# A change to a kernel

A Trainium2 kernel in raw Bass. Each change is traced through the code before it is run; then its result is given, and at the end why.

## The inputs

From the reference program:

~~~python
kernel_name = 'mk_conv_attn_hybrid_d2_conv_nchw512_r4_dbc99f'
~~~

The reference program's inputs, by name, type and shape:

~~~text
x: float32 [16, 128, 28, 28]
L0_conv_dw_w: float32 [128, 1, 3, 3]
L0_conv_dw_b: float32 [128]
L0_conv_bn1_g: float32 [128]
L0_conv_bn1_b: float32 [128]
L0_conv_bn1_m: float32 [128]
L0_conv_bn1_v: float32 [128]
L0_conv_pw_w: float32 [128, 128, 1, 1]
L0_conv_pw_b: float32 [128]
L0_conv_bn2_g: float32 [128]
L0_conv_bn2_b: float32 [128]
L0_conv_bn2_m: float32 [128]
L0_conv_bn2_v: float32 [128]
L1_attn_Wq: float32 [128, 128]
L1_attn_Wk: float32 [128, 128]
L1_attn_Wv: float32 [128, 128]
L1_ffn_Wr: float32 [128, 8]
L1_ffn_W1: float32 [8, 128, 512]
L1_ffn_b1: float32 [8, 512]
L1_ffn_W2: float32 [8, 512, 128]
L1_ffn_b2: float32 [8, 128]
~~~

## The kernel

This version passes the check below. Parts that the changes do not touch are left out, as marked.

~~~python
from contextlib import ExitStack
import concourse.bass as bass
from concourse import mybir
F32 = mybir.dt.float32
F16 = mybir.dt.float16
BF16 = mybir.dt.bfloat16
I32 = mybir.dt.int32
U32 = mybir.dt.uint32
ALU = mybir.AluOpType
ACT = mybir.ActivationFunctionType
AX = mybir.AxisListType
P = 128
IMAGES, SIDE = 16, 28
L = SIDE * SIDE
HALF = L // 2
TOKENS = IMAGES * L
TT, NT = 112, 7
# ... lines 18 to 23 left out
E, HID = 8, 512
FC = HID // P
WSCALE = 64.0
# ... lines 27 to 34 left out
BANK = 512
DEEP = 4
EARLY_IMAGES = 13
EARLY = -(-(2 * EARLY_IMAGES * L - E * (TILE - 1)) // TILE)
LATE = TILES - EARLY
HELD = IMAGES - 2
AHEAD = 4
HELD_AT = (0, 12)
LATE_TABLES_AT = 26
PADS_AT = 44
# ... lines 45 to 57 stand in the diff
    xs16 = nc.dram_tensor("dispatched_rows", (XROWS, ROW), F16, kind="Internal").ap()
    xs = xs16.bitcast(U32)
    ys = nc.dram_tensor("expert_rows", (2 * TOKENS, P), F32, kind="Internal").ap()
    x_img = a["x"].rearrange("b c h w -> b c (h w)")
    out_img = out.rearrange("b c h w -> b c (h w)")
    with ExitStack() as ctx:
        def sb(name, shape, dt):
            return ctx.enter_context(nc.sbuf_tensor(name, shape, dt))
        def sem(name):
            return ctx.enter_context(nc.semaphore(name))
        psum = [ctx.enter_context(nc.psum_tensor(f"pair_{n}", [P, 2 * BANK], F32)) for n in "abcd"]
        pa, pb, pc, pd = psum
# ... lines 70 to 72 left out
        before = sb("before", [P, P], BF16)
# ... lines 74 to 77 left out
        chan = sb("chan", [P, 10], F32)
        dw_w = sb("dw_w", [P, TAPS], F32)
        dw64 = sb("dw64", [P, TAPS], F32)
        tap_diag = sb("tap_diag", [P, 2, TAPS, P], F16)
        bn = sb("bn", [P, 2, 8], F32)
        wr = sb("wr", [P, E], F32)
        wr_c = sb("wr_c", [P, E], F32)
# ... lines 85 to 92 stand in the diff
        two_rows = sb("two_rows", [P, P], F16)
        xb_x1 = sb("xb_x1", [P, 4 * L], F32)
        xb = xb_x1[:, 0:2 * L].rearrange("p (u l) -> p u l", u=2)
        x1 = xb_x1[:, 2 * L:4 * L].rearrange("p (u l) -> p u l", u=2)
        xn64 = sb("xn64", [P, L], F32)
        padx = sb("padx", [P, 2, 2, PAD, PAD], F16)
        h1 = sb("h1", [P, L], F32)
        h2 = sb("h2", [P, L], F32)
# ... lines 101 to 104 left out
        ln = sb("ln", [TT, 5, 2 * NT], F32)
# ... lines 106 to 108 left out
        rstd = sb("rstd", [P, NORMS], F32)
        shift = sb("shift", [P, NORMS], F32)
        xn = sb("xn", [TT, NT, P], F32)
        xt = sb("xt", [P, L], F32)
        xf = sb("xf", [TT, NT, P], F32)
        sq = sb("sq", [P, L], BF16)
        sk = sb("sk", [P, L], BF16)
        sv = sb("sv", [TT, NT * P], BF16)
        seen_g = sb("seen_g", [P, NT * (L + TT)], BF16)
# ... lines 118 to 123 stand in the diff
        rs = sb("rs", [TT, 12, NT], F32)
        chosen = sb("chosen", [TT, (NT + 1) * E], BF16)
        base = sb("base", [P, E], F32)
        descend = sb("descend", [P, E], F32)
        token = sb("token", [TT, NT], F32)
        tcount = sb("tcount", [P, E, MAXT], F32)
        tsmall = sb("tsmall", [P, 9, E], F32)
# ... lines 131 to 144 left out
        g = seen_g[:, 0:4 * FC * TILE].bitcast(F32).rearrange("p (u f k) -> p u f k", u=2, f=FC)
        ghl = xb_x1[:, 0:2 * FC * TILE].bitcast(F16).rearrange("p (u h k) -> p u h k", u=2, h=2)
        y = xb_x1[:, 2 * FC * TILE:2 * FC * TILE + DEEP * 2 * P].rearrange("p (u s c) -> p u s c", u=DEEP, s=2)
# ... lines 148 to 152 left out
        w1_place = w1[:, :, :].rearrange("p n c -> p (n c)").bitcast(F32)
        w2_place = w2[:, :, :].rearrange("p n c -> p (n c)").bitcast(F32)
        yl = w1_place[0:TT, 0:4 * NT * P].rearrange("p (u t k d) -> p u t k d", u=2, t=NT, k=2)
        ysum = w2_place[0:TT, 0:2 * NT * P].rearrange("p (u t d) -> p u t d", u=2, t=NT)
        o = w2_place[:, 2 * NT * P:2 * NT * P + 2 * L].rearrange("p (u l) -> p u l", u=2)
        S = {n: sem(n) for n in (
            "w_loaded", "pool_const", "w_turned", "w_copied", "consts_ready", "bn_var", "bn_root",
            "dve_taps", "taps_ready", "dve_set", "b2_split", "b2_moved",
            "x_loaded_0", "x_loaded_1", "again_0", "again_1", "gstat_ready", "gmean_ready", "gvar_ready", "xn_ready", "xhi_ready", "xlo_ready", "conv_ready",
            "h1_ready", "pwm_ready", "pw_ready", "h2_ready", "x1_ready",
            "stats1_ready", "stats2_ready", "var_ready", "root_ready", "norm_ready",
            "t1_ready", "xn1_ready", "xnt_ready", "xt_ready",
# ... lines 165 to 171 stand in the diff
            "h_ready", "g_ready", "g_hi_ready", "ghl_ready", "arg_ready", "tanh_ready", "gate_ready",
            "dest_ready", "y_ready", "y_copied", "stored_0", "stored_1", "stored_2", "stored_3",
            "yl_loaded_0", "yl_loaded_1", "ysum_ready", "yt_ready", "o_ready", "out_0", "out_1",
        )}
        block = ctx.enter_context(nc.Block())
        PAIRS = IMAGES // 2
        def some(value):
            return not (isinstance(value, int) and value <= 0)
        class Step:
            def __init__(self, k, j, u, held=False):
                self.k, self.j, self.u, self.held = k, j, u, held
            def image(self, d):
                if isinstance(self.k, int) and not 0 <= self.k - d < IMAGES:
                    return None
                if isinstance(self.k, int) and self.held != (d == 4 and self.k - d >= HELD):
                    return None
                return self.k - d, self.j + (self.u - d) // 2, (self.u - d) % 2
            def normed(self):
                return self.image(0) or self.image(2) or self.image(4)
        def held_step(i):
            return Step(i + 4, (i + 4) // 2, i % 2, held=True)
        def steps(eng, body, end=STEPS):
            for k in range(LOOP_FROM):
                body(Step(k, k // 2, k % 2))
            with eng.Fori(LOOP_FROM // 2, LOOP_TO // 2) as j:
                body(Step(2 * j, j, 0))
# ... lines 198 to 203 stand in the diff
            return nc.values_load_multi_w_load_instructions(
                entries[0:1, bass.ds(t, count)], engines=[engine], min_val=0, max_val=most,
                skip_runtime_bounds_check_because="VectorE has bounded every entry of the tables")[1]
        def batch_of(t):
            return t // DEEP, t // DEEP % 2
        @block.sync
        def _(sp):
# ... lines 211 to 214 left out
                sp.dma_start(w_raw[:, 3, :], a["L0_conv_pw_w"].rearrange("o c h w -> o (c h w)")).then_inc(S["w_loaded"], 16)
                sp.dma_start(dw_w[:, :], a["L0_conv_dw_w"].rearrange("c k h w -> c (k h w)")).then_inc(S["w_loaded"], 16)
                for n, name in list(enumerate(CHANNEL_PARAMETERS))[:5]:
                    sp.dma_start(chan[:, n:n + 1], a["L0_conv_" + name].rearrange("(c k) -> c k", k=1)).then_inc(S["w_loaded"], 16)
                sp.dma_start(wr[:, :], a["L1_ffn_Wr"]).then_inc(S["w_loaded"], 16)
                sp.dma_start(b2_raw[:, :], a["L1_ffn_b2"].rearrange("(k e) d -> k (e d)", k=1)).then_inc(S["w_loaded"], 16)
# ... lines 221 to 226 stand in the diff
                r0 = E * REGION + n * TILE
# ... lines 228 to 243 stand in the diff
                    sp.dma_start(t2_all[:, bass.ds(i * L, L)], t2[:, u, :]).then_inc(S[f"t2_kept_{u}"], 16)
                    if not isinstance(i, int) or i + 2 < IMAGES:
                        sp.dma_start(x1[:, u, :], x_img[bass.ds(i + 2, 1)].rearrange("a c l -> c (a l)")).then_inc(S[f"again_{u}"], 16)
                if step.image(0) and (not isinstance(step.k, int) or step.k + 2 < IMAGES):
                    i, _, u = step.image(0)
                    sp.wait_ge(S["xn_ready"], i + 1)
                    sp.dma_start(xb[:, u, :], x_img[bass.ds(i + 2, 1)].rearrange("a c l -> c (a l)")).then_inc(S[f"x_loaded_{u}"], 16)
# ... lines 251 to 258 left out
            def load_tile(t):
                q, half = batch_of(t)
                slot = t % DEEP
                if some(2 * (t - DEEP + 1)):
                    sp.wait_ge(S["h_ready"], 2 * (t - DEEP + 1))
                sp.dma_start_transpose(xrt[:, slot, :, :], xs16[bass.ds(tiles_at[t], TILE), 0:2 * P]).then_inc(S[f"xrt_loaded_{slot}"], 16)
                if slot == 0 and some(q - 1):
                    sp.wait_ge(S["dest_ready"], q - 1)
                sp.dma_start(fld[:, half, slot, :, :], xs16[bass.ds(tiles_at[t], TILE), 2 * P:ROW].bitcast(F32).rearrange("(s p) c -> p s c", p=P)).then_inc(S[f"fields_{half}"], 16)
            def place_pads():
                sp.wait_ge(S["tables_late"], 1)
                pads_at = table(mybir.EngineType.SP, pad_at, 0, E, XROWS - TILE)
                for e in range(E):
                    sp.dma_start(xs[bass.ds(pads_at[e], TILE), :].rearrange("(s p) c -> p s c", p=P), pad_rows[:, :, :].bitcast(U32)).then_inc(S["padded"], 16)
# ... lines 273 to 279 left out
            for t in range(AHEAD, TILES):
                if t == PADS_AT:
                    place_pads()
                if t == EARLY:
                    sp.wait_ge(S["sent_0"], 16 * 2 * NT * PAIRS)
                    sp.wait_ge(S["sent_1"], 16 * 2 * NT * PAIRS)
# ... lines 286 to 289 left out
            for u in range(DEEP):
                if some(32 * ((TILES - u + DEEP - 1) // DEEP)):
                    sp.wait_ge(S[f"stored_{u}"], 32 * ((TILES - u + DEEP - 1) // DEEP))
            y_img = ys.rearrange("(b p r) d -> b p (r d)", b=IMAGES, p=TT)
            def load_y(i, j, u):
                if some(i - 1):
                    sp.wait_ge(S["ysum_ready"], i - 1)
                sp.dma_start(yl[:, u, :, :, :].rearrange("p t k d -> p (t k d)"),
                             y_img[bass.ds(i, 1)].rearrange("a p r -> p (a r)")).then_inc(S[f"yl_loaded_{u}"], 16)
# ... lines 299 to 304 left out
        def _(pool):
# ... lines 306 to 319 left out
            const(G.memset(avg_all[:], 1.0 / P))
# ... lines 321 to 350 left out
            def gate(name, value):
                pool.wait_ge(S[name], value)
                pool.sem_inc(S["gates"], 1)
            rows_end = pool.to_reg(XROWS - 1)
            table_end = pool.to_reg(2 * TOKENS - 1)
            def body(step):
                if step.image(0):
                    i, _, u = step.image(0)
                    gate("xhi_ready", i + 1)
                    G.tensor_tensor(padx[:, 1, u, 1:1 + SIDE, 1:1 + SIDE], xn64[:, :].rearrange("p (h w) -> p h w", w=SIDE),
                                    padx[:, 0, u, 1:1 + SIDE, 1:1 + SIDE], ALU.subtract).then_inc(S["xlo_ready"], 1)
                if not step.image(4):
                    return
                i, j, u = step.image(4)
# ... lines 365 to 367 left out
            def low_rows(i, u):
                pool.wait_ge(S["hi_ready"], i + 1)
                G.tensor_tensor(rows[:, u, :, P:2 * P], xf[:, :, :], rows[:, u, :, 0:P], ALU.subtract).then_inc(S["lo_ready"], 1)
                gate("lo_ready", i + 1)
                gate("rows_ready", i + 1)
            def send_rows(u, t):
                for k in range(2):
                    pool.indirect_dma_start(
                        xs, bass.IndirectOffsetOnAxis(ap=pos[:, u, t, k:k + 1].bitcast(U32), axis=0),
                        rows[:, u, t, :].bitcast(U32), None, bounds_check=rows_end, oob_is_err=False).then_inc(S[f"sent_{u}"], 16)
            steps(pool, body)
            def store_tile(t):
# ... lines 380 to 382 left out
                for s in range(2):
                    pool.indirect_dma_start(
                        ys, bass.IndirectOffsetOnAxis(ap=dest[:, half, slot, s:s + 1].bitcast(U32), axis=0),
                        y[:, slot, s, :], None, bounds_check=table_end, oob_is_err=False).then_inc(S[f"stored_{slot}"], 16)
            for t in range(TILES):
                for i in range(HELD, IMAGES):
# ... lines 389 to 395 left out
        def _(pe):
            T = nc.tensor
            pe.wait_ge(S["pool_const"], POOL_CONSTS)
            pe.wait_ge(S["w_loaded"], 16 * W_LOADS)
            for n in range(4):
                last = T.transpose(pa[:, n * P:(n + 1) * P], w_raw[:, n, :], ident[:])
            last.then_inc(S["w_turned"], 1)
            T.matmul(pc[:, 0:E], avg_all[:], wr[:], start=True, stop=True).then_inc(S["w_turned"], 1)
            pe.wait_ge(S["w_copied"], 2)
            def group_mean(i):
                if some(i - 2):
# ... lines 407 to 412 stand in the diff
                        pe.wait_ge(S["h2_ready"], i)
                    pe.wait_ge(S["taps_ready"], 1)
                    pe.wait_ge(S["xhi_ready"], i + 1)
                    pe.wait_ge(S["xlo_ready"], i + 1)
                for p in range(first, end):
                    tap, h = p // 2, p % 2
                    ky, kx = tap // 3, tap % 3
                    for m, (wp, xp) in enumerate(((0, 0), (0, 1), (1, 0))):
                        last = T.matmul(pa[:, h * BANK:h * BANK + HALF], tap_diag[:, wp, tap, :],
# ... lines 422 to 425 left out
            def pointwise(i):
                pe.wait_ge(S["pwm_ready"], i + 1)
                pe.wait_ge(S["h1_ready"], i + 1)
                for h in range(2):
                    last = T.matmul(pa[:, h * BANK:h * BANK + HALF], pw_masked[:], h1[:, h * HALF:(h + 1) * HALF], start=True, stop=True)
                last.then_inc(S["pw_ready"], 1)
            def turn_x1(i, u):
                if some(NT * i - 1):
                    pe.wait_ge(S["seen_ready"], NT * i - 1)
                if some(i):
                    pe.wait_ge(S["xt_ready"], i)
                pe.wait_ge(S["x1_ready"], i + 1)
                for t in range(NT):
                    last = T.transpose(pb[0:TT, t * P:(t + 1) * P], x1[:, u, t * TT:(t + 1) * TT], ident[:])
                last.then_inc(S["t1_ready"], 1)
            def turn_xn(i):
                pe.wait_ge(S["xn1_ready"], i + 1)
                for t in range(NT):
                    last = T.transpose(pb[:, t * P:t * P + TT], xn[:, t, :], ident[0:TT, 0:TT])
                last.then_inc(S["xnt_ready"], 1)
            def project(i, w, ready):
                for c0, c1 in ((0, BANK), (BANK, L)):
                    last = T.matmul(pc[:, c0:c1], w_t[:, w, :], xt[:, c0:c1], start=True, stop=True)
                last.then_inc(S[ready], 1)
            def queries(step, i):
                if some(i):
# ... lines 452 to 457 stand in the diff
                pe.wait_ge(S["sq_ready"], i + 1)
                project(i, 1, "k_ready")
            def values(i):
                for t in range(NT):
                    last = T.matmul(pb[0:TT, t * P:(t + 1) * P], xt[:, t * TT:(t + 1) * TT], w_t[:, 2, :], start=True, stop=True)
                last.then_inc(S["v_ready"], 1)
            def scores(i, ts):
                for t in ts:
                    width = L - t * TT
                    if t == 0:
                        pe.wait_ge(S["sk_ready"], i + 1)
                        if some(i - 1):
# ... lines 470 to 474 left out
                    pair = (pd, pb)[t % 2]
                    for c0 in range(0, width, BANK):
                        c1 = min(c0 + BANK, width)
                        last = T.matmul(pair[0:TT, c0:c1], sk[:, t * TT:(t + 1) * TT], sq[:, t * TT + c0:t * TT + c1], start=True, stop=True)
                    last.then_inc(S["score_ready"], 1)
            def attend(step, i):
                pe.wait_ge(S["tri_ready"], i + 1)
                pe.wait_ge(S["sv_ready"], i + 1)
# ... lines 483 to 488 stand in the diff
                        l0 = max(t * TT, h * HALF)
                        last = T.matmul(pc[:, h * BANK + l0 - h * HALF:h * BANK + HALF], sv[:, t * P:(t + 1) * P],
                                        seen[:, t * L + l0:t * L + (h + 1) * HALF], start=(t == 0), stop=(t == tiles[-1]))
                last.then_inc(S["att_ready"], 1)
            def turn_t2(i, u):
                scored = min(i + 2, IMAGES) if isinstance(i, int) else i + 2
                pe.wait_ge(S["seen_ready"], NT * scored)
                if some(i):
                    pe.wait_ge(S["rank_read"], i)
                pe.wait_ge(S["t2_ready"], i + 1)
                for t in range(NT):
                    T.transpose(pd[0:TT, t * P:(t + 1) * P], t2[:, u, t * TT:(t + 1) * TT], ident[:])
                for t in range(NT):
                    last = T.matmul(pd[0:TT, LOGITS + t * E:LOGITS + (t + 1) * E], t2[:, u, t * TT:(t + 1) * TT], wr_c[:], start=True, stop=True)
                last.then_inc(S["t2t_ready"], 1)
            def rank(i, pair):
                pe.wait_ge(S["xn2_ready"], i + 1)
                pe.wait_ge(S["chosen_ready"], i + 1)
                T.matmul(pair[:, 0:(NT + 1) * E], before[0:TT, :], chosen[:, :], start=True, stop=False)
                for t in range(NT):
                    n_after = NT - t
                    last = T.matmul(pair[:, (t + 1) * E:(NT + 1) * E].rearrange("p (t e) -> p t e", e=E), ones[0:TT, :],
                                    chosen[:, t * E:(t + 1) * E].rearrange("p (k e) -> p k e", k=1).broadcast_to([TT, n_after, E]),
                                    start=False, stop=(t == NT - 1))
                last.then_inc(S["rank_ready"], 1)
            def body(step):
# ... lines 515 to 520 stand in the diff
                    conv(cnv[0], cnv[2], 0, 1)
                if att:
                    scores(att[0], (3,))
                if cnv:
                    conv(cnv[0], cnv[2], 1, 2)
                if att:
                    scores(att[0], (4,))
# ... lines 528 to 551 left out
                if moe:
                    rank(moe[0], pd)
            steps(pe, body)
            def held_t2(i):
                pe.wait_ge(S["h2_ready"], IMAGES)
# ... lines 557 to 559 left out
                for t in range(NT):
                    T.transpose(pa[0:TT, t * P:(t + 1) * P], t2[:, i % 2, t * TT:(t + 1) * TT], ident[:])
                for t in range(NT):
                    last = T.matmul(pa[0:TT, LOGITS + t * E:LOGITS + (t + 1) * E], t2[:, i % 2, t * TT:(t + 1) * TT], wr_c[:], start=True, stop=True)
# ... lines 564 to 566 left out
            pe.wait_ge(S["w_lo_ready"], 2 * E)
            pe.wait_ge(S["rank_read"], HELD)
            def hidden(t):
                w0 = experts[t] * HID
                hp, slot = (pb, pc)[t % 2], t % DEEP
                if some(2 * (t - 1)):
                    pe.wait_ge(S["g_ready"], 2 * (t - 1))
                pe.wait_ge(S[f"xrt_loaded_{slot}"], 16 * (t // DEEP) + 16)
                for f in range(FC):
                    for m, (wp, xp) in enumerate(((0, 0), (0, 1), (1, 0))):
                        last = T.matmul(hp[:, f * TILE:(f + 1) * TILE], w1[:, wp, bass.ds(w0 + f * P, P)],
# ... lines 578 to 580 left out
            def output(t):
                w0, c0 = experts[t] * HID, experts[t] * P
                if some(t - 1):
                    pe.wait_ge(S["y_copied"], t - 1)
                pe.wait_ge(S["ghl_ready"], 2 * t + 2)
                for s in range(2):
                    b0 = (t % 2) * BANK + s * P
                    dst = pd[:, b0:b0 + P]
                    T.matmul(dst, two_rows[:], b2[:, bass.ds(c0, P)], start=True, stop=False)
                    for f in range(FC):
                        for m, (wp, gp) in enumerate(((0, 0), (1, 0), (0, 1))):
                            last = T.matmul(dst, ghl[:, t % 2, gp, f * TILE + s * P:f * TILE + (s + 1) * P],
                                            w2[:, wp, bass.ds(w0 + f * P, P)], start=False, stop=(f == FC - 1 and m == 2))
# ... lines 594 to 602 left out
            pe.wait_ge(S["t2_ready"], IMAGES)
            hidden(1)
            for t in range(TILES):
                for i in range(HELD, IMAGES):
                    if t == HELD_AT[i - HELD]:
                        held_t2(i)
                    if t == HELD_AT[i - HELD] + 8:
                        rank(i, pa)
# ... lines 611 to 615 left out
            def turn_sum(i, j, u):
                if some(i - 1):
                    pe.wait_ge(S["o_ready"], i - 1)
                pe.wait_ge(S["ysum_ready"], i + 1)
                for t in range(NT):
                    last = T.transpose((pa, pb)[u][:, t * P:t * P + TT], ysum[:, u, t, :], ident[0:TT, 0:TT])
# ... lines 622 to 628 left out
        def _(act):
            A = nc.scalar
# ... lines 631 to 635 left out
            A.activation(bn[:, :, 1], bn[:, :, 0], ACT.Sqrt).then_inc(S["bn_root"], 1)
            def halves(pair):
                return pair[:, :].rearrange("p (h c) -> p h c", h=2)[:, :, 0:HALF]
            act.wait_ge(S["consts_ready"], 1)
            def group_norm(i, u):
                if some(i):
                    act.wait_ge(S["xlo_ready"], i)
                A.activation(xn64[:, :], xb[:, u, :], ACT.Identity, scale=gs[:, 22:23], bias=shift[:, GN:GN + 1]).then_inc(S["xn_ready"], 1)
                if some(i - 1):
                    act.wait_ge(S["conv_ready"], i - 1)
                act.wait_ge(S["xn_ready"], i + 1)
                A.activation(padx[:, 0, u, 1:1 + SIDE, 1:1 + SIDE], xn64[:, :].rearrange("p (h w) -> p h w", w=SIDE),
                             ACT.Identity).then_inc(S["xhi_ready"], 1)
            def first_relu(i):
                if some(i):
                    act.wait_ge(S["pw_ready"], i)
                act.wait_ge(S["conv_ready"], i + 1)
                A.activation(h1[:, :].rearrange("p (h c) -> p h c", h=2), halves(pa), ACT.Relu,
                             scale=bn[:, 0, 2:3], bias=bn[:, 0, 7:8]).then_inc(S["h1_ready"], 1)
            def second_relu(i):
                if some(i):
                    act.wait_ge(S["x1_ready"], i)
                act.wait_ge(S["pw_ready"], i + 1)
                A.activation(h2[:, :].rearrange("p (h c) -> p h c", h=2), halves(pa), ACT.Relu,
                             scale=bn[:, 1, 6:7], bias=bn[:, 1, 7:8]).then_inc(S["h2_ready"], 1)
            def norm_rows(out_, pair, n0, ts, done, width=P):
                for t in ts:
                    last = A.activation(out_[:, t, 0:width], pair[0:TT, t * P:t * P + width], ACT.Identity,
                                        scale=rstd[0:TT, n0 + t:n0 + t + 1], bias=shift[0:TT, n0 + t:n0 + t + 1])
                if NT - 1 in ts:
                    last.then_inc(S[done], 1)
            def copy_xt(i):
                if some(i):
                    act.wait_ge(S["v_ready"], i)
                act.wait_ge(S["xnt_ready"], i + 1)
                A.activation(xt[:, :].rearrange("p (t k) -> p t k", k=TT), pb[:, 0:NT * P].rearrange("p (t k) -> p t k", k=P)[:, :, 0:TT],
                             ACT.Copy).then_inc(S["xt_ready"], 1)
            def see(i):
                for t in range(NT):
                    if t == 0:
                        if some(i):
                            act.wait_ge(S["att_ready"], i)
                    act.wait_ge(S["score_ready"], i * NT + t + 1)
                    A.activation(seen[:, t * L + t * TT:(t + 1) * L], (pd, pb)[t % 2][0:TT, 0:L - t * TT], ACT.Sign).then_inc(S["seen_ready"], 1)
            def high_rows(i, j, u):
                if some(16 * 2 * NT * j):
                    act.wait_ge(S[f"sent_{u}"], 16 * 2 * NT * j)
# ... lines 683 to 691 stand in the diff
            def body(step):
# ... lines 693 to 700 stand in the diff
                if add:
                    if some(add[0]):
                        act.wait_ge(S["xnt_ready"], add[0])
                    norm_rows(xn, pb, 0, range(NT), "xn1_ready")
                if norm:
                    group_norm(norm[0], norm[2])
# ... lines 707 to 710 left out
                if moe:
                    if some(moe[0]):
                        act.wait_ge(S["lo_ready"], moe[0])
                    norm_rows(xf, pd, NT, range(NT), "xn2_ready", P - 1)
# ... lines 715 to 721 left out
            def gelu(t):
                hp = (pb, pc)[t % 2]
                if some(2 * (t - 1)):
                    act.wait_ge(S["ghl_ready"], 2 * (t - 1))
                for h in range(2):
                    act.wait_ge(S["h_ready"], 2 * t + h + 1)
                    A.activation(half_of(g, t, h), hp[:, h * BANK:(h + 1) * BANK], ACT.Gelu, scale=1.0 / WSCALE).then_inc(S["g_ready"], 1)
            def gate_tanh(q, half):
                act.wait_ge(S["arg_ready"], q + 1)
                A.activation(tanh[:, half, :, :], arg[:, half, :, :], ACT.Tanh).then_inc(S["tanh_ready"], 1)
# ... lines 732 to 734 left out
            for t in range(TILES):
                for i in range(HELD, IMAGES):
# ... lines 737 to 742 left out
                    if at + 4 <= t < at + 8:
                        norm_rows(xf, pa, NT, range(2 * (t - at - 4), min(2 * (t - at - 3), NT)), "xn2_ready", P - 1)
# ... lines 745 to 751 left out
            with act.Fori(0, PAIRS) as j:
                for u in range(2):
                    i = 2 * j + u
                    act.wait_ge(S["o_ready"], i + 1)
                    act.dma_start(out_img[bass.ds(i, 1)].rearrange("a c l -> c (a l)"), o[:, u, :]).then_inc(S[f"out_{u}"], 16)
# ... lines 757 to 759 left out
        def _(dve):
            V = nc.vector
            class Chain:
                def __init__(self, name, base):
                    self.name, self.base, self.n = name, base, 0
                def __call__(self, ins, part=None, image=None):
                    ins.then_inc(S[self.name], 1)
                    self.n += 1
                    if part is not None:
                        group_sums(part, image)
                    dve.wait_ge(S[self.name], self.base + self.n)
            def bc_last(ap, n):
                return ap.rearrange("p (t k) -> p t k", k=1).broadcast_to([ap.shape[0], ap.shape[1], n])
            def bc_mid(ap, n):
                return ap.rearrange("p (k e) -> p k e", k=1).broadcast_to([ap.shape[0], n, ap.shape[1]])
# ... lines 775 to 788 left out
            link(V.tensor_tensor(bn[:, :, 3], chan[:, 0:2], chan_bn[:, :, 2], ALU.subtract))
# ... lines 790 to 792 left out
            V.tensor_copy(w_t[:, :, :].rearrange("p n c -> p (n c)"), pa[:, 0:4 * P]).then_inc(S["w_copied"], 1)
            V.tensor_tensor(wr_c[:, :], wr[:, :], pc[:, 0:E], ALU.subtract).then_inc(S["w_copied"], 1)
            V.tensor_scalar(bn[:, 0, 2:3], bn[:, 0, 6:7], 1.0 / (WSCALE * WSCALE), None, ALU.mult).then_inc(S["consts_ready"], 1)
            def make_taps():
                link = Chain("dve_taps", 0)
                link(V.tensor_scalar(dw64[:, :], dw_w[:, :], WSCALE, None, ALU.mult))
# ... lines 799 to 801 left out
                for tap in range(TAPS):
                    last = V.scalar_tensor_tensor(out=tap_diag[:, 1, tap, :], in0=ident[:], scalar=dw64[:, tap:tap + 1],
                                                  in1=tap_diag[:, 0, tap, :], op0=ALU.mult, op1=ALU.subtract)
                last.then_inc(S["taps_ready"], 1)
            def group_sums(part, image):
                if not image:
                    return
                i, j, u = image
# ... lines 810 to 813 left out
                elif part == 1:
                    V.bn_stats(gst[:, 6:12], xb[:, u, HALF:L]).then_inc(S["dve_w"], 1)
# ... lines 816 to 825 left out
                elif part == 6:
                    dve.wait_ge(S["dve_w"], 3 * i + 3)
                    V.scalar_tensor_tensor(out=gs[:, 9:10], in0=gs[:, 4:5], scalar=float(L // 4), in1=gs[:, 5:6],
                                           op0=ALU.mult, op1=ALU.add).then_inc(S["gstat_ready"], 1)
            def group_variance(i):
                dve.wait_ge(S["gmean_ready"], i + 1)
                V.tensor_scalar(gs[:, 14:15], pc[:, 0:1], 0.25, None, ALU.mult)
                V.tensor_scalar(gs[:, 15:16], pc[:, 1:2], 1.0 / L, EPS, ALU.mult, ALU.add)
                V.tensor_scalar(gs[:, 16:17], pc[:, 0:1], -0.25, None, ALU.mult).then_inc(S["gvar_ready"], 1)
                dve.wait_ge(S["gvar_ready"], i + 1)
                V.scalar_tensor_tensor(out=var[:, GN:GN + 1], in0=gs[:, 14:15], scalar=gs[:, 16:17], in1=gs[:, 15:16], op0=ALU.mult, op1=ALU.add)
            def token_stats(pair, n0, done):
                for t in range(NT):
                    last = V.bn_stats(st[:, 6 * (n0 + t):6 * (n0 + t) + 6], pair[0:TT, t * P:(t + 1) * P])
                last.then_inc(S[done], 1)
            def variances(link, step):
                if step.image(2):
                    dve.wait_ge(S["stats1_ready"], step.image(2)[0] + 1)
                if step.image(4):
                    dve.wait_ge(S["stats2_ready"], step.image(4)[0] + 1)
                stats = st[:, :].rearrange("p (t k) -> p k t", k=6)
                V.tensor_tensor(ln[:, 0, :], stats[:, 1], stats[:, 4], ALU.add)
                V.tensor_tensor(ln[:, 2, :], stats[:, 2], stats[:, 5], ALU.add)
                link(V.tensor_tensor(ln[:, 1, :], stats[:, 1], stats[:, 4], ALU.subtract))
# ... lines 850 to 856 stand in the diff
                if step.image(0):
# ... lines 858 to 864 stand in the diff
                dve.wait_ge(S["h1_ready"], i + 1)
                if some(i):
                    dve.wait_ge(S["pw_ready"], i)
                link(V.tensor_reduce(gs[:, 24:25], h1[:, :], AX.X, ALU.max))
                link(V.tensor_scalar(gs[:, 25:26], gs[:, 24:25], DW_THRESH, None, ALU.is_ge))
                V.tensor_scalar(pw_masked[:], w_t[:, 3, :], gs[:, 25:26], None, ALU.mult).then_inc(S["pwm_ready"], 1)
# ... lines 871 to 882 left out
            def hide_later(i):
                if some(NT * i + NT):
                    dve.wait_ge(S["seen_ready"], NT * i + NT)
                diag = seen.rearrange("p (t k) -> p t k", k=L + TT)[:, :, 0:TT]
                V.tensor_tensor(diag, diag, bc_mid(causal[0:TT, :], NT), ALU.mult).then_inc(S["tri_ready"], 1)
            def add_attention(i, j, u):
                if some(16 * j):
# ... lines 890 to 892 left out
                V.tensor_tensor(t2[:, u, :].rearrange("p (t h q) -> p h q t", t=NT, h=2),
                                pc[:, :].rearrange("p (h c) -> p h c", h=2)[:, :, 0:HALF].rearrange("p h (q t) -> p h q t", t=NT),
# ... lines 895 to 897 left out
            def pick(link, values, best, out_mask, parts, image):
                link(V.tensor_reduce(rs[:, best, :], rt3(values), AX.X, ALU.max), parts[0], image)
                link(V.tensor_tensor(rt3(1), rt3(values), bc_last(rs[:, best, :], E), ALU.is_equal), parts[1], image)
                link(V.tensor_tensor(rt3(2), rt3(1), bc_mid(descend[0:TT, :], NT), ALU.mult), parts[2], image)
                link(V.tensor_reduce(rs[:, 3, :], rt3(2), AX.X, ALU.max), parts[3], image)
                link(V.tensor_tensor(rt3(out_mask), rt3(2), bc_last(rs[:, 3, :], E), ALU.is_equal), parts[4], image)
            def take_logits(i, pair):
                V.tensor_copy(rt[:, 10, :], pair[0:TT, LOGITS:LOGITS + NT * E]).then_inc(S["logit_read"], 1)
            def route(i, j, u, following):
# ... lines 907 to 909 left out
                link(V.tensor_tensor(rt3(0), rt3(10), bc_last(rstd[0:TT, NT:2 * NT], E), ALU.mult), 0, following)
# ... lines 911 to 914 left out
                if some(16 * 2 * NT * j):
# ... lines 916 to 919 left out
                V.tensor_tensor(fields[:, :, 2], rs[:, 2, :], rs[:, 0, :], ALU.subtract)
                link(V.tensor_scalar(token[:, :], token[:, :], float(L), None, ALU.add))
                return link
            def place(link, i, u, pair):
                dve.wait_ge(S["rank_ready"], i + 1)
                link(V.tensor_tensor(rt3(7), pair[0:TT, 0:NT * E].rearrange("p (t e) -> p t e", e=E), bc_mid(base[0:TT, :], NT), ALU.add))
                V.tensor_tensor(base[:, :], base[:, :], pair[:, NT * E:(NT + 1) * E], ALU.add).then_inc(S["rank_read"], 1)
                dve.wait_ge(S["rank_read"], i + 1)
                V.tensor_tensor(rt3(8), rt3(4), rt3(7), ALU.mult)
                link(V.tensor_tensor(rt3(9), rt3(6), rt3(7), ALU.mult))
                V.tensor_reduce(rs[:, 10, :], rt3(8), AX.X, ALU.add)
# ... lines 931 to 943 stand in the diff
                following = step.image(-1) if not isinstance(step.k, int) or step.k + 1 < IMAGES else None
# ... lines 945 to 950 stand in the diff
                    dve.wait_ge(S["t1_ready"], add[0] + 1)
                    token_stats(pb, 0, "stats1_ready")
                if moe:
                    dve.wait_ge(S["t2t_ready"], moe[0] + 1)
                    token_stats(pd, NT, "stats2_ready")
# ... lines 956 to 966 stand in the diff
                    z_link = route(*moe, following)
                else:
                    for part in range(SUM_PARTS):
                        group_sums(part, following)
                if add:
                    spikes(sq[:, :], pc[:, 0:L], add[0], Q_THRESH, "q_ready", "sq_ready")
                if cnv:
                    mask_weights(cnv[0])
                if add:
                    spikes(sv[:, :], pb[0:TT, 0:NT * P], add[0], V_THRESH, "v_ready", "sv_ready")
                    spikes(sk[:, :], pc[:, 0:L], add[0], K_THRESH, "k_ready", "sk_ready")
                if moe:
# ... lines 979 to 986 stand in the diff
                    keep_early()
                if isinstance(step.k, int) and step.k == EARLY_IMAGES + 4:
                    early_tables()
            def counts(link, from_, shift_, compare, n):
                link(V.scalar_tensor_tensor(out=tsmall[:, 0, :], in0=descend[:, :], scalar=float(REGION), in1=from_, op0=ALU.mult, op1=ALU.add))
                link(V.tensor_scalar(tsmall[:, 1, :], tsmall[:, 0, :], -float(E * REGION + shift_), None, ALU.add))
# ... lines 993 to 1009 left out
            def early_tables():
# ... lines 1011 to 1018 left out
                V.tensor_tensor(used[:, 1:E], tsmall[:, 5, 1:E], tsmall[:, 5, 0:E - 1], ALU.subtract)
# ... lines 1020 to 1022 left out
            def late_tables():
# ... lines 1024 to 1027 left out
                link(V.tensor_tensor(tsmall[:, 7, :], tsmall[:, 2, :], used[:, 0:E], ALU.subtract))
# ... lines 1029 to 1034 left out
            def split_b2():
                V.tensor_scalar(b2_tmp[:, 0, :], b2_raw[:, :], WSCALE, None, ALU.mult).then_inc(S["b2_split"], 1)
                dve.wait_ge(S["b2_split"], 1)
                V.scalar_tensor_tensor(out=b2_tmp[:, 1, :], in0=b2_raw[:, :], scalar=WSCALE, in1=b2_tmp[:, 0, :],
                                       op0=ALU.mult, op1=ALU.subtract).then_inc(S["b2_split"], 1)
# ... lines 1040 to 1042 left out
            def fields(q, half):
                f = fld[:, half, :, :, :]
                first = q * DEEP
                if some(32 * (q - 1)):
# ... lines 1047 to 1053 left out
                V.scalar_tensor_tensor(out=arg[:, half, 0:count, :], in0=mine[:, half, 0:count, :], scalar=0.5, in1=f[:, :, :, 2],
                                       op0=ALU.subtract, op1=ALU.mult).then_inc(S["arg_ready"], 1)
                V.tensor_tensor(dest[:, half, 0:count, :], mine[:, half, 0:count, :], f[:, :, :, 0], ALU.add).then_inc(S["dest_ready"], 1)
            def split(t):
                if some(t - 1):
# ... lines 1059 to 1062 left out
                for h in range(2):
                    dve.wait_ge(S["g_hi_ready"], 2 * t + h + 1)
                    V.tensor_tensor(ghl[:, t % 2, 1, h * 2 * TILE:(h + 1) * 2 * TILE], gv(t, h),
                                    ghl[:, t % 2, 0, h * 2 * TILE:(h + 1) * 2 * TILE], ALU.subtract).then_inc(S["ghl_ready"], 1)
            def gv(t, h):
                return g[:, t % 2, 2 * h:2 * h + 2, :].rearrange("p f k -> p (f k)")
            def gate(q, half):
                dve.wait_ge(S["tanh_ready"], q + 1)
                V.tensor_scalar(share[:, half, :, :], tanh[:, half, :, :], 0.5 / WSCALE, 0.5 / WSCALE, ALU.mult, ALU.add).then_inc(S["gate_ready"], 1)
            def gated(t):
# ... lines 1073 to 1076 left out
                if some(32 * q):
                    dve.wait_ge(S[f"stored_{slot}"], 32 * q)
                b0 = (t % 2) * BANK
                V.tensor_tensor(y[:, slot, :, :], pd[:, b0:b0 + 2 * P].rearrange("p (s c) -> p s c", s=2),
# ... lines 1081 to 1085 left out
            for t in range(TILES):
                for i in range(HELD, IMAGES):
                    at, step = HELD_AT[i - HELD], held_step(i)
                    norm_link = Chain("dve_norm", DVE_STEPS["norm"] * (i + 4))
                    if t == at + 1:
                        dve.wait_ge(S["t2t_ready"], i + 1)
                        token_stats(pa, NT, "stats2_ready")
                        take_logits(i, pa)
# ... lines 1094 to 1100 stand in the diff
                        place(z_link, i, i % 2, pa)
                if t == LATE_TABLES_AT:
                    late_tables()
                gated(t)
                if t % DEEP == 2 and t + 2 < TILES:
                    q, half = batch_of(t + 2)
                    fields(q, half)
# ... lines 1108 to 1112 left out
            def sum_rows(i, j, u):
                if some(i - 1):
# ... lines 1115 to 1117 left out
            def add_rows(i, j, u):
                dve.wait_ge(S["yt_ready"], i + 1)
                if some(16 * j):
                    dve.wait_ge(S[f"out_{u}"], 16 * j)
                V.tensor_tensor(o[:, u, :].rearrange("p (q t) -> p t q", t=NT), (pa, pb)[u][:, 0:NT * P].rearrange("p (t k) -> p t k", k=P)[:, :, 0:TT],
                                t2_all[:, bass.ds(i * L, L)].rearrange("p (t k) -> p t k", k=TT), ALU.add).then_inc(S["o_ready"], 1)
# ... lines 1124 to 1152 left out
~~~

## The check

Each version is built for the chip and then run in the instruction-level simulator with its race detector on. The run must end, and the outputs must be finite and agree with the reference within bounds. A version can fail by a data race, a semaphore race, a deadlock, NaN or inf, wrong values, a read of memory that it has not written, or a refusal by the build. The simulator fills memory that was never written with NaN and refuses most reads of bytes that still belong to an earlier tile.

## Change 1, to the kernel above

~~~diff
--- before.py
+++ after.py
@@ -45,13 +45,13 @@
 POOL_CONSTS = 28
 W_LOADS = 17
 GELU_HALF = FC // 2
-STAGE_LOADS = 5
+WEIGHTS_FROM, WEIGHTS_TO = 1, E + 1
 CHANNEL_PARAMETERS = ("dw_b", "pw_b", "bn1_g", "bn1_b", "bn1_m", "bn1_v", "bn2_g", "bn2_b", "bn2_m", "bn2_v")
 GN = 2 * NT
 LOGITS = NT * P
 NORMS = 2 * NT + 1
 STEPS = IMAGES + 3
-LOOP_FROM, LOOP_TO = 6, IMAGES - 2
+LOOP_FROM, LOOP_TO = 10, IMAGES - 2
 SUM_PARTS = 7
 DVE_STEPS = {"x": 4, "norm": 7, "z": 16}
 def build(nc, a, out):
@@ -85,8 +85,6 @@
         avg_all = sb("avg_all", [P, P], F32)
         w1 = sb("w1", [P, 2, E * HID], F16)
         w2 = sb("w2", [P, 2, E * HID], F16)
-        w_stage = sb("w_stage", [P, 2, HID], F32)
-        w_last = sb("w_last", [P, HID], F32)
         b2_raw = sb("b2_raw", [1, E * P], F32)
         b2 = sb("b2", [P, E * P], F16)
         b2_tmp = sb("b2_tmp", [1, 2, E * P], F16)
@@ -118,6 +116,7 @@
         seen = seen_g[0:TT, :]
         t2 = sb("t2", [P, 2, L], F32)
         t2_all = sb("t2_all", [P, IMAGES * L], F32)
+        staged = t2_all[:, IMAGES * L - 2 * E * HID:IMAGES * L].rearrange("p (n e h) -> p n e h", n=2, e=E)
         rows = sb("rows", [TT, 2, NT, ROW], F16)
         pos = sb("pos", [TT, 2, NT, 2], I32)
         rt = sb("rt", [TT, 12, NT * E], F32)
@@ -165,7 +164,7 @@
             "q_ready", "k_ready", "v_ready", "sq_ready", "sk_ready", "sv_ready",
             "score_ready", "seen_ready", "tri_ready", "att_ready", "t2_ready", "t2_kept_0", "t2_kept_1",
             "t2t_ready", "logit_read", "xn2_ready", "hi_ready", "lo_ready", "chosen_ready", "rank_ready", "rank_read",
-            "rows_ready", "sent_0", "sent_1", "gates", "stage_loaded", "w_shifted", "w_hi_ready", "w_lo_ready",
+            "rows_ready", "sent_0", "sent_1", "gates", "stage_loaded", "w_mean", "w_centred", "b1_loaded", "w_hi_ready", "w_lo_ready",
             "dve_w", "dve_x", "dve_norm", "dve_z", "dve_tab", "dve_b",
             "dve_early", "early_kept", "tables_early", "tables_late", "pad_ready", "padded",
             "xrt_loaded_0", "xrt_loaded_1", "xrt_loaded_2", "xrt_loaded_3", "fields_0", "fields_1",
@@ -198,6 +197,8 @@
                 body(Step(2 * j + 1, j, 1))
             for k in range(LOOP_TO, end):
                 body(Step(k, k // 2, k % 2))
+        def with_weights(step):
+            return isinstance(step.k, int) and WEIGHTS_FROM <= step.k < WEIGHTS_TO
         def table(engine, entries, t, count, most):
             if isinstance(t, int):
                 count = min(count, TILES - t)
@@ -221,6 +222,10 @@
             sp.dma_start(xb[:, 1, :], x_img[1]).then_inc(S["x_loaded_1"], 16)
             sp.dma_start(x1[:, 0, :], x_img[0]).then_inc(S["again_0"], 16)
             sp.dma_start(x1[:, 1, :], x_img[1]).then_inc(S["again_1"], 16)
+            for e in range(E):
+                sp.dma_start(staged[:, 0, e, :], a["L1_ffn_W1"][e]).then_inc(S["stage_loaded"], 16)
+                sp.dma_start(staged[:, 1, e, :].rearrange("p (f d) -> p f d", f=FC),
+                             a["L1_ffn_W2"][e].rearrange("(f p) d -> p f d", p=P)).then_inc(S["stage_loaded"], 16)
             sp.wait_ge(S["pad_ready"], 3)
             spare = TILES - LEAST_TILES + 1
             for n in range(spare):
@@ -228,16 +233,12 @@
                 sp.dma_start(xs[r0:r0 + TILE, :].rearrange("(s p) c -> p s c", p=P), pad_rows[:, :, :].bitcast(U32)).then_inc(S["padded"], 16)
             def body(step):
                 j = step.j
-                if step.u == 0 and step.image(0):
-                    if some(2 * j):
-                        sp.wait_ge(S["w_lo_ready"], 2 * j)
-                    w1_rows = a["L1_ffn_W1"][bass.ds(j, 1)].rearrange("a d h -> d (a h)")
-                    sp.dma_start(w_stage[0:TT, 0, :], w1_rows[0:TT, :]).then_inc(S["stage_loaded"], 16)
-                    sp.dma_start(w_stage[TT:P - 1, 0, :], w1_rows[TT:P - 1, :]).then_inc(S["stage_loaded"], 16)
-                    sp.dma_start(w_stage[P - 1:P, 0, :], a["L1_ffn_b1"][bass.ds(j, 1)]).then_inc(S["stage_loaded"], 16)
-                    sp.dma_start(w_last[:, :], w1_rows[P - 1:P, :].broadcast_to([P, HID])).then_inc(S["stage_loaded"], 16)
-                    sp.dma_start(w_stage[:, 1, :].rearrange("p (f d) -> p f d", f=FC),
-                                 a["L1_ffn_W2"][bass.ds(j, 1)].rearrange("a (f p) d -> p (a f) d", p=P)).then_inc(S["stage_loaded"], 16)
+                if with_weights(step):
+                    n = step.k - WEIGHTS_FROM
+                    sp.wait_ge(S["w_mean"], n + 1)
+                    sp.dma_start(staged[P - 1:P, 0, n, :], a["L1_ffn_b1"][n:n + 1]).then_inc(S["b1_loaded"], 16)
+                    if n == E - 1:
+                        sp.wait_ge(S["w_lo_ready"], 2 * E)
                 if step.image(3):
                     i, _, u = step.image(3)
                     sp.wait_ge(S["t2_ready"], i + 1)
@@ -407,6 +408,9 @@
                     pe.wait_ge(S["sk_ready"], i - 2)
                 pe.wait_ge(S["gstat_ready"], i + 1)
                 T.matmul(pc[:, 0:2], group_avg[:], gs[:, 8:10], start=True, stop=True).then_inc(S["gmean_ready"], 1)
+            def weight_mean(n):
+                pe.wait_ge(S["stage_loaded"], 32 * n + 32)
+                T.matmul(pc[:, BANK:2 * BANK], avg_all[:], staged[:, 0, n, :], start=True, stop=True).then_inc(S["w_mean"], 1)
             def conv(i, u, first, end):
                 if first == 0:
                     if some(i):
@@ -452,6 +456,8 @@
                     pe.wait_ge(S["t2_ready"], i)
                 if step.image(0):
                     pe.wait_ge(S["gvar_ready"], i + 3)
+                if with_weights(step):
+                    pe.wait_ge(S["w_centred"], step.k - WEIGHTS_FROM + 1)
                 pe.wait_ge(S["xt_ready"], i + 1)
                 project(i, 0, "q_ready")
             def keys(i):
@@ -483,6 +489,8 @@
                 pe.wait_ge(S["sk_ready"], i + 1)
                 if step.image(0):
                     pe.wait_ge(S["gvar_ready"], i + 4)
+                if with_weights(step):
+                    pe.wait_ge(S["w_centred"], step.k - WEIGHTS_FROM + 1)
                 for h in range(2):
                     tiles = [t for t in range(NT) if t * TT < (h + 1) * HALF]
                     for t in tiles:
@@ -515,6 +523,8 @@
                 norm, cnv, add, att, moe = (step.image(d) for d in range(5))
                 if norm:
                     group_mean(norm[0])
+                if with_weights(step):
+                    weight_mean(step.k - WEIGHTS_FROM)
                 if att:
                     scores(att[0], (0, 1, 2))
                 if cnv:
@@ -683,9 +693,10 @@
                 act.wait_ge(S["xn2_ready"], i + 1)
                 A.activation(rows[:, u, :, 0:P], xf[:, :, :], ACT.Identity).then_inc(S["hi_ready"], 1)
             def high_weights(j):
-                act.wait_ge(S["w_shifted"], j + 1)
-                A.activation(w1[:, 0, bass.ds(j * HID, HID)], w_stage[:, 0, :], ACT.Copy, scale=WSCALE).then_inc(S["w_hi_ready"], 1)
-                A.activation(w2[:, 0, bass.ds(j * HID, HID)], w_stage[:, 1, :], ACT.Copy, scale=WSCALE).then_inc(S["w_hi_ready"], 1)
+                act.wait_ge(S["w_centred"], j + 1)
+                act.wait_ge(S["b1_loaded"], 16 * j + 16)
+                A.activation(w1[:, 0, bass.ds(j * HID, HID)], staged[:, 0, j, :], ACT.Copy, scale=WSCALE).then_inc(S["w_hi_ready"], 1)
+                A.activation(w2[:, 0, bass.ds(j * HID, HID)], staged[:, 1, j, :], ACT.Copy, scale=WSCALE).then_inc(S["w_hi_ready"], 1)
             def deviations(step):
                 act.wait_ge(S["var_ready"], step.k + 1)
                 A.activation(root[:, :], var[:, :], ACT.Sqrt).then_inc(S["root_ready"], 1)
@@ -693,8 +704,8 @@
                 norm, cnv, add, att, moe = (step.image(d) for d in range(5))
                 if att:
                     see(att[0])
-                if norm and step.u == 1:
-                    high_weights(step.j)
+                if with_weights(step):
+                    high_weights(step.k - WEIGHTS_FROM)
                 if step.normed():
                     deviations(step)
                     act.wait_ge(S["norm_ready"], step.k + 1)
@@ -850,7 +861,7 @@
                 link(V.tensor_tensor(ln[:, 3, :], ln[:, 1, :], ln[:, 1, :], ALU.mult))
                 link(V.scalar_tensor_tensor(out=ln[:, 4, :], in0=ln[:, 3, :], scalar=P / 4.0, in1=ln[:, 2, :], op0=ALU.mult, op1=ALU.add))
                 V.tensor_scalar(var[0:TT, 0:GN], ln[:, 4, :], 1.0 / P, EPS, ALU.mult, ALU.add).then_inc(S["var_ready"], 1)
-            def scales(link, step):
+            def scales(link, step, pair):
                 dve.wait_ge(S["root_ready"], step.k + 1)
                 dve.wait_ge(S["var_ready"], step.k + 1)
                 newton(link, var[:, :], root[:, :], newt[:, 0, :], newt[:, 1, :], rstd[:, :])
@@ -858,7 +869,11 @@
                     V.tensor_scalar(gs[:, 22:23], rstd[:, GN:GN + 1], WSCALE, None, ALU.mult)
                     V.scalar_tensor_tensor(out=shift[:, GN:GN + 1], in0=gs[:, 16:17], scalar=WSCALE, in1=rstd[:, GN:GN + 1],
                                            op0=ALU.mult, op1=ALU.mult)
-                V.scalar_tensor_tensor(out=shift[0:TT, 0:GN], in0=ln[:, 0, :], scalar=-0.5, in1=rstd[0:TT, 0:GN],
+                if step.image(4):
+                    last_channel = pair[0:TT, 0:NT * P].rearrange("p (t c) -> p c t", c=P)[:, P - 1, :]
+                    V.scalar_tensor_tensor(out=shift[0:TT, NT:GN], in0=last_channel, scalar=-1.0, in1=rstd[0:TT, NT:GN],
+                                           op0=ALU.mult, op1=ALU.mult)
+                V.scalar_tensor_tensor(out=shift[0:TT, 0:NT], in0=ln[:, 0, 0:NT], scalar=-0.5, in1=rstd[0:TT, 0:NT],
                                        op0=ALU.mult, op1=ALU.mult).then_inc(S["norm_ready"], 1)
             def mask_weights(i):
                 link = Chain("dve_x", DVE_STEPS["x"] * i)
@@ -931,13 +946,13 @@
                 link(V.tensor_reduce(rs[:, 11, :], rt3(9), AX.X, ALU.add))
                 V.tensor_copy(pos[:, u, :, :].rearrange("p t k -> p k t"), rs[:, 10:12, :]).then_inc(S["rows_ready"], 1)
                 assert link.n == DVE_STEPS["z"], link.n
-            def shift_weights(j):
-                dve.wait_ge(S["stage_loaded"], 16 * STAGE_LOADS * (j + 1))
-                V.tensor_tensor(w_stage[0:P - 1, 0, :], w_stage[0:P - 1, 0, :], w_last[0:P - 1, :], ALU.subtract).then_inc(S["w_shifted"], 1)
+            def centre_weights(j):
+                dve.wait_ge(S["w_mean"], j + 1)
+                V.tensor_tensor(staged[0:P - 1, 0, j, :], staged[0:P - 1, 0, j, :], pc[0:P - 1, BANK:2 * BANK], ALU.subtract).then_inc(S["w_centred"], 1)
             def low_weights(j):
                 dve.wait_ge(S["w_hi_ready"], 2 * j + 2)
                 for w, stage in ((w1, 0), (w2, 1)):
-                    V.scalar_tensor_tensor(out=w[:, 1, bass.ds(j * HID, HID)], in0=w_stage[:, stage, :], scalar=WSCALE,
+                    V.scalar_tensor_tensor(out=w[:, 1, bass.ds(j * HID, HID)], in0=staged[:, stage, j, :], scalar=WSCALE,
                                            in1=w[:, 0, bass.ds(j * HID, HID)], op0=ALU.mult, op1=ALU.subtract).then_inc(S["w_lo_ready"], 1)
             def body(step):
                 norm, cnv, add, att, moe = (step.image(d) for d in range(5))
@@ -945,6 +960,8 @@
                 norm_link = Chain("dve_norm", DVE_STEPS["norm"] * step.k)
                 if norm:
                     group_variance(norm[0])
+                if with_weights(step):
+                    centre_weights(step.k - WEIGHTS_FROM)
                 if att:
                     hide_later(att[0])
                 if add:
@@ -956,11 +973,11 @@
                     take_logits(moe[0], pd)
                 if step.normed():
                     variances(norm_link, step)
-                    scales(norm_link, step)
+                    scales(norm_link, step, pd)
                 if att:
                     add_attention(*att)
-                if norm and step.u == 1:
-                    low_weights(step.j)
+                if with_weights(step):
+                    low_weights(step.k - WEIGHTS_FROM)
                 if isinstance(step.k, int) and step.k == 0:
                     make_taps()
                 if moe:
@@ -979,8 +996,6 @@
                     place(z_link, moe[0], moe[2], pd)
                 if cnv:
                     add_block(*cnv)
-                if norm and step.u == 0:
-                    shift_weights(step.j)
                 if isinstance(step.k, int) and step.k == 2:
                     split_b2()
                 if isinstance(step.k, int) and step.k == EARLY_IMAGES + 3:
@@ -1094,7 +1109,7 @@
                         variances(norm_link, step)
                     if t == at + 3:
                         norm_link.n = DVE_STEPS["norm"] - 4
-                        scales(norm_link, step)
+                        scales(norm_link, step, pa)
                     if t == at + 4:
                         z_link = route(i, i // 2, i % 2, None)
                     if t == at + 9:
~~~

### Trace

1. The diff, hunk by hunk.
 - Constants: `STAGE_LOADS` goes, `WEIGHTS_FROM, WEIGHTS_TO = 1, E + 1` arrives, and `LOOP_FROM` goes from 6 to 10.
 - SBUF: `w_stage` and `w_last` go; `staged` is a view of the last 2*8*512 = 8192 columns of `t2_all`.
 - Semaphores: `w_shifted` goes; `w_mean`, `w_centred`, `b1_loaded` arrive.
 - `with_weights(step)` is new.
 - SP preamble: 16 DMAs into `staged`, all on `stage_loaded`.
 - SP body: the gated staging goes; b1 goes to partition 127 of `staged`, with a wait on `w_lo_ready`.
 - PE: `weight_mean` writes the second bank of `pc`; `queries` and `attend` gain waits on `w_centred`; the body calls `weight_mean`.
 - ACT: `high_weights` reads `staged`, runs in steps 1 to 8.
 - DVE: `scales` takes `pair` and computes the second half of `shift` from the last channel; `centre_weights` and `low_weights` use `staged`; call sites move; the held part passes `pa`.

2. Steps and loop. `with_weights` needs an integer k in 1..8, so n = 0..7. The Fori runs j = 5 and 6, k = 10 to 13, beyond all weight steps. Each n runs once on SP, PE, ACT and DVE.

3. Does `staged` collide with kept images? `t2_all` has 16*784 = 12544 columns, so `staged` begins at 4352. Images 0 to 4 end at 3920; image 5 covers 3920 to 4703 and is the first overlap. It is stored by SP in step 8 (`step.image(3)` gives 5). In that step n = 7, and `sp.wait_ge(S["w_lo_ready"], 2 * E)` stands before the store. DVE increments it twice for each expert, giving 16 after `low_weights(7)`, which follows the ACT reads through `w_hi_ready`. The overlap is closed.

4. Can that SP wait deadlock? `low_weights(7)` in DVE step 8 follows `add_attention`, whose reuse of t2 slot 1 needs image 3 kept, issued in SP step 6. ACT needs b1 number 7, issued just before the SP wait. Nothing needed by `low_weights(7)` is issued later on SP, on the printed lines.

5. Is the second bank of `pc` free when `weight_mean` writes it? In step k, `group_mean(k)` first waits `sk_ready >= k-2`. The last reader of `pc` in step k-1 is `spikes(sk...)` for image k-3, whose increment brings `sk_ready` to k-2; DVE runs `add_attention` before it. For k = 1 only `pc[:, 0:E]` in the first bank was used, and `w_copied` was waited. After it, `attend` and `queries` wait `w_centred >= k`, so DVE has finished reading. `group_variance` reads the other bank. This place is ordered.

6. Is the algebra kept? With x' = (x - x_last)*rstd, LayerNorm is x' minus its channel mean, so W^T xhat = (W - column mean)^T x'. Channel 127 of x' is zero, which frees its row for b1. `avg_all` holds 1/P, and the matmul broadcasts the column mean over partitions. The new shift, -x_last*rstd, matches. Row 127 is replaced by b1 only after `w_mean >= n+1`, and DVE subtracts on partitions 0 to 126 only. Values agree.

7. Is `pair` still intact in `scales`? `pd` is filled before `t2t_ready`; the later `rank` into `pd` waits `xn2_ready`, which ACT gives after `norm_ready`. In the held part `pa` is read at `at + 3`, while the norm rows begin at `at + 4` and `rank` at `at + 8`. The new `shift` write has one PSUM input and precedes the increment on the same strict FIFO engine. No gap appears.

8. `b1_loaded`: could b1 number n+1 be in flight while ACT waits for 16*n+16? SP issues n+1 after `w_mean >= n+2`. PE issues that matmul after `group_mean(n+2)`, which waits `gstat_ready`. DVE gives that in step n+1 from `group_sums`, after `low_weights(n)`, which waits for both ACT increments of expert n. ACT made those only past its `b1_loaded` wait. So one DMA is outstanding at a time, and this count is exact.

9. `stage_loaded`: the same question. SP issues, for e in 0..7, two DMAs each with `.then_inc(S["stage_loaded"], 16)` and no wait between them. Total 256. PE waits `pe.wait_ge(S["stage_loaded"], 32 * n + 32)`: 32 for n = 0, 64 for n = 1, 160 for n = 4, 256 for n = 7. At the first wait up to 16 DMAs may be in flight on one semaphore.

10. What can meet the value 32? The Trainium skill's DMA page says a DMA's 16 increments come from engines that finish independently, and that completion is not FIFO per issuing engine. It says directly that with two DMAs in flight on one semaphore, a wait for a multiple of 16 can pass before the earlier DMA has landed, because the later one's early increments fill the count. HWDGE can also post 16-k increments at once. So 32 can be reached by parts of expert 1's loads while partitions of W1[0] or W2[0] are still missing. Only the last wait, 256, covers every increment.

11. Does another wait close it? The removed version gated each group by `w_lo_ready`, and waited for 80*(j+1), the whole of what was outstanding; that gate has gone. On the new path, `weight_mean(0)` has `pool_const`, `w_loaded`, `w_copied` and `gstat_ready` before it; the x loads behind that `gstat_ready`, images 0 and 1, are issued before the stage DMAs and say nothing of them. `w_mean`, `w_centred` and `w_hi_ready` all derive from this same PE wait, and the W2 half on ACT rests on it through `w_centred`. Nothing orders the loads. Issue order on SP does not help, by the same page.

12. Weighing. Steps 3, 5 and 8 close the overlay, the bank and the b1 count. Step 9 stays open: a partial threshold on a semaphore shared by 16 ungated DMAs, met by different increments. It is structural, present on every schedule whether or not the bytes are late, and a detector checking waits should object at the first such wait or at an increment concurrent with it. The unordered read of `staged` is the same fault seen as a data race, ranked second. The forecast is a semaphore race on `stage_loaded`.

Verdict before the run: it fails with a semaphore race (chance of passing: 12 in 100).

### Result

The version failed with a semaphore race.

~~~text
SemaphoreRace: PE (I-2764) waits for semaphore $162 stage_loaded >= 32, which can be met by SP (I-68) (incremented it to 16), SP (I-69) (incremented it to 32) and also by SP (I-82) (incremented it to 240), SP (I-83) (incremented it to 256): on hardware the wait may pass after either.
~~~

## Trying a fix

Steps 9 to 11 found this fault. PE (I-2764) is the wait for 32 in `weight_mean(0)`; SP (I-68) and (I-69) load expert 0, while SP (I-82) and (I-83), which reach 240 and 256, load expert 7. Only the full count, `32 * E`, excludes uncounted increments.

~~~diff
--- before.py
+++ after.py
@@ -410,5 +410,5 @@
                 T.matmul(pc[:, 0:2], group_avg[:], gs[:, 8:10], start=True, stop=True).then_inc(S["gmean_ready"], 1)
             def weight_mean(n):
-                pe.wait_ge(S["stage_loaded"], 32 * n + 32)
+                pe.wait_ge(S["stage_loaded"], 32 * E)
                 T.matmul(pc[:, BANK:2 * BANK], avg_all[:], staged[:, 0, n, :], start=True, stop=True).then_inc(S["w_mean"], 1)
             def conv(i, u, first, end):
~~~

The sixteen stage DMAs add 256 in all, so every `weight_mean` now waits for all of them, and `centre_weights`, `high_weights` and `low_weights` inherit that order. SP issues all sixteen before any body wait, so no cycle arises, and space and semaphores stay the same. The early load and the overlay remain. The remaining risk is a second fault hidden by the first, such as in the left-out lines; the `b1_loaded` chain and the reuse of `pc` hold on recount. Chance of passing: 88 in 100.

The patched version passed the check.

The run confirms that the wait for 256 removes the semaphore race and that no second fault shows in the simulator; the patched version was not run on a chip. The patch cures the fault and keeps the early loads in `staged`. It gives up overlap: expert 0's mean now waits for expert 7's loads too. One semaphore for each expert, with a wait for 32, would keep that overlap; no run tested it.

## Why change 1 failed

The rule that decides the case is the one on the Trainium skill's DMA page: completion is not FIFO per issuing engine, and transfers in flight on one semaphore can fill each other's count. A threshold below the sum of what is in flight names no particular load, unless each increment that the wait does not count is ordered after the wait or after the increments that it counts. Before the change, SP held each later group behind `w_lo_ready`, so each wait counted all that was outstanding.

The fault could give wrong values on a chip. The page reports stale partitions measured on trn2 with such a shared semaphore, so the mean, the subtraction and the `w2` copy could read weights not yet landed. That is not run for this kernel.

The trace in hindsight. Steps 9 to 11 decided it, and they hold.

The pass of the patched version agrees, under the checker, with steps 3, 4, 5, 7 and 8: the overlay, the SP wait, the second `pc` bank, the last-channel read and `b1_loaded`. Its values within bounds support step 6. Step 5 passes over k = 2, where `group_mean(2)` has no wait on `sk_ready` and DVE step 1 has no `spikes`; there the wait on `gstat_ready` orders the bank, since DVE gives that count after `centre_weights(0)`. Step 4 on slot reuse in `add_attention` and step 7 on ACT's waits in the held part rest partly on left-out lines. The data race ranked second in step 12 is the same fault. It was not reported separately, and the repaired wait orders those reads as well.

To carry over. When a change issues several DMA loads ahead on one semaphore and drops the wait that kept groups apart, compare each threshold with the sum of all increments that can have been issued by that wait. If the threshold is lower, look at each increment that the wait does not count: it is safe when it is ordered after the wait, or after the increments that the wait counts. If it is ordered after neither, the wait identifies no particular load.
